# A change to a kernel

A Trainium2 kernel in raw Bass. Each change is traced through the code before it is run; then its result is given, and at the end why.

## The inputs

From the reference program:

~~~python
kernel_name = 'mk_cond_resid_d4_seqx_r4_10edf6'
~~~

The reference program's inputs, by name, type and shape:

~~~text
x: float32 [32, 64, 512]
itok_Bx257_0_4111: int32 [32, 257]
itok_B_37_3939: int32 [32]
itok_B_0_7: int32 [32]
itok_B_0_3: int32 [32]
itok_B_0_6: int32 [32]
L0_cond_Wq: float32 [512, 512]
L0_cond_Wk: float32 [256, 512]
L0_cond_Wv: float32 [256, 512]
L0_cond_Wo: float32 [512, 512]
L0_cond_q_norm_scale: float32 [64]
L0_cond_k_norm_scale: float32 [64]
L0_cond_k_blocks: float32 [4112, 4, 16, 64]
L0_cond_v_blocks: float32 [4112, 4, 16, 64]
L1_cond_weights: float32 [8, 64, 64]
L2_cond_W_base: float32 [512, 512]
L2_cond_Wt: float32 [512, 512]
L2_cond_A: float32 [4, 16, 512]
L2_cond_B_w: float32 [4, 512, 16]
L2_cond_Wp: float32 [512, 512]
L2_cond_scaling: float32 [4]
L3_cond_W: float32 [512, 512]
L3_cond_A: float32 [8, 16, 512]
L3_cond_Bm: float32 [8, 512, 16]
L3_cond_scalings: float32 [8]
~~~

## The kernel

This version passes the check below. Parts that the changes do not touch are left out, as marked.

~~~python
import concourse.bass as bass
from concourse import mybir
from contextlib import ExitStack
import numpy as np
NB, NT, D = 32, 64, 512
G, HD = 4, 64
BLOCK, WINDOW, NSLOT = 16, 256, 257
NPOOL = 16 * NSLOT
TILES = NB // 2
C = D // 128
WS = 21
NW = 5
WX = WS + NW
WK = WS * BLOCK
CH = 3
KP = WK // CH
SP_ = KP // BLOCK
NE2, NE3, RANK = 4, 8, 16
STAGES = 3
NONE = 1 << 20
NEG = 1.0e30
SHIFT = 271
WIN_COLS = 32 * WS
TABLE_ROWS = NB * NSLOT + WS - WS + 4
_WIDTHS = [[("ident", 128), ("inv", 32), ("tpos", 1), ("same_batch", 128), ("of3", NE3)],
           [("order", NW * NW * NB), ("off", 1), ("win", 1), ("toff", NW * BLOCK), ("code", 1), ("ones", NB)]]
CONST, NCONST = {}, [0, 0]
for _k in range(2):
    for _n, _w in _WIDTHS[_k]:
        CONST[_n] = (_k, NCONST[_k], _w)
        NCONST[_k] += _w
def constants():
    t = [np.zeros((rows, n), np.float32) for rows, n in zip((128, NB), NCONST)]
    def put(name, a):
        k, c, w = CONST[name]
        t[k][:a.shape[0], c:c + w] = a.reshape(a.shape[0], w)
    p = np.arange(128)
    put("ident", np.eye(128))
    inv = np.float32(1.0) / (np.float32(10000.0) ** (np.arange(32, dtype=np.float32) / np.float32(32)))
    put("inv", np.broadcast_to(inv.astype(np.float32), (128, 32)))
    put("tpos", (p % NT)[:, None])
    put("same_batch", (p[:, None] // 64 == p[None, :] // 64))
    put("of3", (p[:, None] // RANK == np.arange(NE3)[None, :]))
    b = np.arange(NB)
    j = np.arange(NW)
    put("order", (NW * (b[:, None, None, None] - b[None, None, None, :]) + j[None, :, None, None] - j[None, None, :, None] > 0))
    put("off", np.arange(BLOCK)[:, None])
    put("win", (NSLOT * b)[:, None])
    put("toff", np.broadcast_to(np.arange(NW * BLOCK), (NB, NW * BLOCK)))
    put("code", (NT * b + 1)[:, None])
    put("ones", np.ones((NB, NB)))
    i = np.arange(WK + SHIFT)
    behind = (p % NT)[:, None] - (i[None, :] - SHIFT)
    masks = np.where((behind >= 0) & (behind < WINDOW), 0.0, -NEG).astype(np.float32)
    return t[0], t[1], masks
def after(eng, sem, value):
    if value > 0:
        eng.wait_ge(sem, value)
def build(nc, xt, xtok, kvrows, wkv, wq, wo, qs, ks, w1, wbn, wt, a2t, b2t, wpt, s2, w3, a3t, b3t, s3,
          table, kvl, subj, ad2, ad3, const, constf, masks, out):
    f32, i32, f16, f32r = mybir.dt.float32, mybir.dt.int32, mybir.dt.float16, mybir.dt.float32r
    ALU, ACT, AX = mybir.AluOpType, mybir.ActivationFunctionType, mybir.AxisListType.X
    ctx = ExitStack()
    with ctx:
        def sb(name, shape, dt=f32):
            return ctx.enter_context(nc.sbuf_tensor(name, shape, dt))
        def sem(name):
            return ctx.enter_context(nc.semaphore(name))
        newkv = nc.dram_tensor("newkv", [NB * NT + 1, 2 * G * HD], f32).ap()
        newkv_t = newkv[1:NB * NT + 1, :].rearrange("(n p) f -> n p f", p=128)
        utab2 = nc.dram_tensor("utab2", [NE3 * NE2, 2, RANK, 512], f32).ap()
        utab3 = nc.dram_tensor("utab3", [NE3, 2, RANK, 512], f32).ap()
        ttab2 = nc.dram_tensor("ttab2", [NE2, 128, C, 2 * RANK], f32).ap()
        ttab3 = nc.dram_tensor("ttab3", [NE3, 128, C, 2 * RANK], f32).ap()
        wtab = nc.dram_tensor("wtab", [8, NT, NT], f32).ap()
        cst = [sb("cst", [128, NCONST[0]]), sb("cst_few", [NB, NCONST[1]])]
        def con(name, rows=128):
            k, c, w = CONST[name]
            return cst[k][0:rows, c:c + w]
# ... lines 80 to 85 left out
        w1tab = sb("w1tab", [NT, 8, 64])
        windows = sb("windows", [128, 4 * CH * 512])
        kv_s = [windows[0:KP, CH * 512 * i:CH * 512 * (i + 1)].rearrange("p (c n) -> p c n", c=CH) for i in range(4)]
        at = [0]
        def part(rows, words, dt=f32):
            v = windows[0:rows, at[0]:at[0] + words]
            at[0] += words
            return v if dt == f32 else v.bitcast(dt)
        same = part(NB, NW * WX * NB // 2, f16).rearrange("p (j n) -> p j n", j=NW)
        blkd = part(NB, WX * NB)
# ... lines 96 to 98 left out
        none = blkd[0:BLOCK, 0:WIN_COLS]
        assert at[0] <= 4 * CH * 512
        kvb = sb("kvb", [128, NB], i32)
        kvi = sb("kvi", [128, NB], i32)
# ... lines 103 to 109 left out
        costab = {"q": sb("qcos", [128, TILES, 64])}
        sintab = {"q": sb("qsin", [128, TILES, 64])}
        s2_s, s3_s = sb("s2_s", [128, 1]), sb("s3_s", [128, 1])
        kvc = sb("kvc", [NB, 2], i32)
        kvcf = sb("kvcf", [NB, 6])
        slots = sb("slots", [NB, 2], i32)
        blk_i = [sb(f"blk_i{i}", [NB, WS], i32) for i in range(2)]
        blk = sb("blk", [NB, WX])
        cover = sb("cover", [NB, NW * BLOCK], f16)
        code = sb("code", [NB, NW * BLOCK])
        wcode = sb("wcode", [NB, NW * BLOCK], f16)
        wt_tok = sb("wt_tok", [NB, NW * BLOCK])
        wt_ge = sb("wt_ge", [NB, NW * BLOCK])
        idx_all = sb("idx_all", [KP, 2 * CH, NB], i32)
        half = sb("half", [128, 8])
        xt_s = [sb(f"xt_s{i}", [128, C, 128]) for i in range(4)]
        xq_s = [sb(f"xq_{w}", [128, C, 128], f32r) for w in ("hi", "lo")]
        sq, t1, t2 = sb("sq", [128, 8, 64]), sb("t1", [128, 8, 64]), sb("t2", [128, 8, 64])
        ss, ms = sb("ss", [128, 8]), sb("ms", [128, 8])
        rstd = [sb(f"rstd{i}", [128, 8]) for i in range(2)]
        qrot = sb("qrot", [128, 512])
        qt_s = [sb(f"qt_s{i}", [128, 512]) for i in range(2)]
        negmax = sb("negmax", [128, G])
        psum_p = [sb(f"psum_p{i}", [128, G]) for i in range(2)]
        rinv = [sb(f"rinv{i}", [128, G]) for i in range(2)]
        w1i = [sb(f"w1i{i}", [128, 128]) for i in range(2)]
        stage = [sb(f"stage{i}", [128, 512]) for i in range(STAGES)]
        wbn_late = sb("wbn_late", [128, C * 512])
        wbn_s = wbn_late[:].rearrange("p (c n) -> p c n", c=C)
        w3_late = sb("w3_late", [128, C * 512])
        w3_s = w3_late[:].rearrange("p (c n) -> p c n", c=C)
        a2_s, b2_s = sb("a2_s", [128, C, 64]), sb("b2_s", [128, C, 64])
        a3_s, b3_s = sb("a3_s", [128, C, 128]), sb("b3_s", [128, 512])
        upt = sb("upt", [128, C, 2, 64])
        ct = sb("ct", [128, 64])
        wpt_late = sb("wpt_late", [128, C * 512])
        wpt_s = wpt_late[:].rearrange("p (c n) -> p c n", c=C)
        ctm = wpt_late[:, 0:512].rearrange("p (e r) -> p e r", e=NE3)
        u2f = wpt_late[:, 512:1024]
        u2c = [wpt_late[:, 1024 + 512 * i:1536 + 512 * i] for i in range(2)]
        early_ctx = ctx.enter_context(ExitStack())
        def early(name, shape, dt=f32):
            return early_ctx.enter_context(nc.sbuf_tensor(name, shape, dt))
        ang = early("ang", [128, TILES, 32])
        turns = early("turns", [128, TILES, 32])
        rest = early("rest", [128, TILES, 32])
        sinx = early("sinx", [128, TILES, 32])
        nsinx = early("nsinx", [128, TILES, 32])
        cosx = early("cosx", [128, TILES, 32])
        wkv_s = early("wkv_s", [128, C, 512])
        kvo = [early(f"kvo{i}", [128, 2, 512]) for i in range(2)]
        costab["k"], sintab["k"] = early("kcos", [128, TILES, 64]), early("ksin", [128, TILES, 64])
        wt_s = early("wt_s", [128, C, 512])
        early_ctx.close()
        prob = [sb(f"prob{i}", [128, G, WK]) for i in range(3)]
        kt_s = [[sb(f"kt_s{i}{p}", [128, WK]) for p in range(2)] for i in range(2)]
        pt_s = [sb(f"pt_s{i}", [KP, CH, 128]) for i in range(G)]
        mask = [sb(f"mask{i}", [128, WK]) for i in range(3)]
        ot_s = [sb(f"ot_{w}", [128, 4, 128], f32r) for w in ("hi", "lo")]
        x1 = wbn_late[:, 0:512]
        xtok_s = stage[0]
        x2_s = [sb(f"x2_{w}", [128, C, 128], f32r) for w in ("hi", "lo")]
        xo = [w3_late[:, 1024 + 512 * i:1536 + 512 * i] for i in range(2)]
        zm = w3_late[:, 0:128]
        tsel = [sb(f"tsel{i}", [128, C, 4, 2 * RANK], f32r) for i in range(2)]
        usel = [stage[1][:], wbn_late[:, 512:1024]]
        bank = [ctx.enter_context(nc.psum_tensor(f"bank{i}", [128, 512], f32)) for i in range(8)]
        sbk = bank[0:4]
        tb = bank[4:6]
        ob = bank[6]
        gb = bank[7]
        names = """l_const l_few l_kvc l_kv l_ad l_scale l_table l_wbn l_w3 l_low l_wt l_wpt l_low3 l_w1tab
            set_dve zeroed row0_stored slot_ready blk_ready blkd_ready blkrow_mm blkrow_ev covered same_ready later_ready
            lose_mm wcode_ready win_mm rows_ready idx_ready tab_ready scale_ready sin_done qtab_ready meta_ready w1_ident
            ka_mm k_sq k_vc k_ss k_ms k_rstd k_t2 k_n k_rot
            wb_ident w3_ident split_hi split_lo up_mm up_ev t2_mm t2_hi t2_ev t3_mm t3_hi t3_ev ct_mm ct_ev u2f_mm u2f_ev
            b3_scaled comb_mm comb_ev wf_mm wf_hi wf_ev u_stored
            l_xtok xq_hi xq_lo q_mm q_sq q_ss q_ms q_rstd q_t2 q_n q_rot qt_mm qt_ev
            kt_mm kt_ev s_mm negs_ready exp_done rinv_ready norm_done pt_mm pt_ev pv_mm ot_hi ot_lo
            wo_mm x1_ready l1_mm x2_hi x2_lo z_mm z_ready out_mm xo_ready""".split()
        S = {n: sem(n) for n in names}
        l_wkv = [sem(f"l_wkv{i}") for i in range(C)]
        l_stage = [sem(f"l_stage{i}") for i in range(STAGES)]
        l_xt = [sem(f"l_xt{i}") for i in range(4)]
        l_mask = [sem(f"l_mask{i}") for i in range(3)]
        l_w1 = [sem(f"l_w1{i}") for i in range(2)]
        l_sel = [sem(f"l_sel{i}") for i in range(2)]
        u2_stored = [sem(f"u2_stored{i}") for i in range(2)]
        kv_stored = [sem(f"kv_stored{i}") for i in range(2)]
        stored = [sem(f"stored{i}") for i in range(2)]
        kv_in = [sem(f"kv_in{i}") for i in range(4)]
        block = ctx.enter_context(nc.Block())
        splits = [(w[0][:, c], w[1][:, c], src[:, c]) for w, src in ((wq_s, wq), (wo_s, wo)) for c in range(C)]
        PAIRS = TILES // 2
        HW = WX * NB // 2
        HR = WIN_COLS // 2
        def x_count(t):
            return 1 if t == 0 else 4 + t // 4 + (1 if t % 4 else 0)
        def tables(eng, w):
            lo, hi = (nscale[w][:, 32 * a:32 * a + 32].unsqueeze(1).to_broadcast([128, TILES, 32]) for a in (0, 1))
            return [eng.tensor_tensor(costab[w][:, :, 0:32], cosx[:], lo, ALU.mult),
                    eng.tensor_tensor(costab[w][:, :, 32:64], cosx[:], hi, ALU.mult),
                    eng.tensor_tensor(sintab[w][:, :, 32:64], sinx[:], lo, ALU.mult),
                    eng.tensor_tensor(sintab[w][:, :, 0:32], nsinx[:], hi, ALU.mult)]
        def kbank(i):
            return [bank[2 * (i % 2)], bank[2 * (i % 2) + 1]]
        @block.sync
        def _(sp):
            sp.dma_start(xt_s[0][:], xt[0]).then_inc(l_xt[0], 16)
            for c in range(C):
                sp.dma_start(wkv_s[:, c], wkv[:, c]).then_inc(l_wkv[c], 16)
            for i in range(1, 4):
                sp.dma_start(xt_s[i][:], xt[i]).then_inc(l_xt[i], 16)
            for w, src in (("q", qs), ("k", ks)):
                sp.dma_start(nscale[w][:], src.partition_broadcast(128)).then_inc(S["l_scale"], 16)
            def store_pair(i):
                sp.wait_ge(S["k_rot"], i + 1)
                sp.wait_ge(S["k_vc"], i + 1)
                for a in range(2):
                    sp.dma_start(newkv_t[2 * i + a], kvo[i % 2][:, a]).then_inc(kv_stored[i % 2], 16)
            pieces = [(wt_s[:, c], wt[:, c], "l_wt") for c in range(C)]
            pieces += [(a2_s[:], a2t, "l_low"), (b2_s[:], b2t, "l_low")]
            pieces += [(wpt_s[:, c], wpt[:, c], "l_wpt") for c in range(C)]
            pieces += [(wbn_s[:, c], wbn[:, c], "l_wbn") for c in range(C)]
            pieces += [(a3_s[:], a3t, "l_low3"), (b3_s[:], b3t, "l_low3")]
            pieces += [(w3_s[:, c], w3[:, c], "l_w3") for c in range(C)]
            each = -(-len(pieces) // PAIRS)
            def load_split(k):
                sp.dma_start(stage[k % STAGES][:], splits[k][2]).then_inc(l_stage[k % STAGES], 16)
            def spread_rows():
                sp.wait_ge(S["rows_ready"], 1)
                for s in range(SP_):
                    sp.dma_start(idx_all[BLOCK * s:BLOCK * s + BLOCK].rearrange("p (k c) b -> p k c b", k=2),
                                 rows.rearrange("p k (c s b) -> p k c s b", c=CH, s=SP_)[:, :, :, s, :]).then_inc(S["idx_ready"], 16)
            for k in range(2):
                load_split(k)
# ... lines 246 to 260 left out
            def load_x(t):
                if t < 4:
                    sp.wait_ge(S["ka_mm"], TILES)
                else:
                    sp.wait_ge(S["xq_lo"], t - 3)
                sp.dma_start(xt_s[t % 4][:], xt[t]).then_inc(l_xt[t % 4], 16)
            def load_mask(b):
                after(sp, S["negs_ready"], 4 * (b - 2))
                o = sp.value_load(offi[0:1, b:b + 1], min_val=0, max_val=SHIFT)
                sp.dma_start(mask[b % 3][:], masks[:, bass.ds(o, WK)]).then_inc(l_mask[b % 3], 16)
# ... lines 271 to 291 left out
            def store_out(t):
                sp.wait_ge(S["xo_ready"], t + 1)
                sp.dma_start(out[t], xo[t % 2]).then_inc(stored[t % 2], 16)
# ... lines 295 to 311 left out
            for j in range(NE3 // 2):
                sp.wait_ge(S["comb_ev"], j + 1)
                for h in range(2):
                    sp.dma_start(utab2[8 * j:8 * j + 8, h], u2c[j % 2]).then_inc(u2_stored[j % 2], 16)
            sp.wait_ge(S["u_stored"], 16 * 5)
            sp.wait_ge(S["split_lo"], len(splits))
            for i in range(2):
                sp.wait_ge(u2_stored[i], 64)
            for k in range(NB):
                t = k // 2
# ... lines 322 to 334 left out
        def _(pool):
            P = nc.gpsimd
# ... lines 337 to 341 left out
            P.memset(psum_p[0][:], 0.0).then_inc(S["zeroed"], 1)
            pool.wait_ge(S["zeroed"], 1)
            P.dma_start(newkv[0:1, :], qt_s[1][127:128]).then_inc(S["row0_stored"], 16)
            pool.wait_ge(S["slot_ready"], 1)
            for i in range(2):
                P.indirect_dma_start(blk_i[i][:], None, table, bass.IndirectOffsetOnAxis(ap=slots[:, i:i + 1], axis=0),
                                     bounds_check=NB * NSLOT + 3, oob_is_err=False).then_inc(S["l_table"], 16)
            pool.wait_ge(S["l_table"], 32)
            P.tensor_copy(blk[:, 0:WS], blk_i[0][:])
            P.tensor_copy(blk[:, WS:WX], blk_i[1][:, 0:NW]).then_inc(S["blk_ready"], 1)
            pool.wait_ge(S["blk_ready"], 1)
            pool.wait_ge(S["l_const"], 16)
            P.tensor_tensor(blkd.rearrange("p (s b) -> p s b", b=NB), blk[:].unsqueeze(2).to_broadcast([NB, WX, NB]),
                            con("ident", NB)[:, 0:NB].unsqueeze(1).to_broadcast([NB, WX, NB]), ALU.mult).then_inc(S["blkd_ready"], 1)
            def root(w, value, i):
                pool.wait_ge(S[w + "_ms"], value)
                P.tensor_tensor(rstd[i][:], ms[:], half[:], ALU.pow).then_inc(S[w + "_rstd"], 1)
            def split_low(k):
                pool.wait_ge(S["split_hi"], k + 1)
                P.tensor_tensor(splits[k][1], stage[k % STAGES][:], splits[k][0].bitcast(f32), ALU.subtract).then_inc(S["split_lo"], 1)
            root("k", 1, 0)
            pool.wait_ge(S["blkrow_ev"], 2)
            for j in range(NW - 2, NW):
                last = P.tensor_scalar(same[:, j, :], blkrow, blk[:, WS + j:WS + j + 1], None, ALU.is_equal)
            last.then_inc(S["same_ready"], 1)
            root("k", 2, 0)
            pool.wait_ge(S["scale_ready"], 1)
            pool.wait_ge(S["sin_done"], 1)
            tables(P, "q")[-1].then_inc(S["qtab_ready"], 1)
            split_low(0)
            root("k", 3, 0)
            split_low(1)
            split_low(2)
            root("k", 4, 0)
            split_low(3)
            root("k", 5, 0)
            split_low(4)
            root("q", 1, 1)
            root("k", 6, 0)
            split_low(5)
            def gather(b, new):
                if new:
                    pool.wait_ge(kv_in[b % 4], 96 * (b // 4) + 48)
                for c in range(CH):
                    P.indirect_dma_start(
                        kv_s[b % 4][:, c, :], None, newkv if new else kvrows,
                        bass.IndirectOffsetOnAxis(ap=idx_all[:, new * CH + c, b:b + 1], axis=0),
                        bounds_check=NB * NT if new else NPOOL * BLOCK - 1, oob_is_err=False,
                    ).then_inc(kv_in[b % 4], 16)
            pool.wait_ge(S["idx_ready"], 16 * SP_)
            for b in range(2):
                gather(b, 0)
            root("k", 7, 0)
            split_low(6)
            root("k", 8, 0)
            split_low(7)
            pool.wait_ge(S["row0_stored"], 16)
            for i in range(2):
                pool.wait_ge(kv_stored[i], 32 * (PAIRS // 2))
            gather(0, 1)
            gather(2, 0)
            gather(1, 1)
            gather(3, 0)
            gather(2, 1)
            for k in range(NB):
                if k >= 1 and k + 2 < NB:
                    gather(k + 2, 1)
                if k >= 1 and k + 3 < NB:
                    pool.wait_ge(S["pv_mm"], k)
                    gather(k + 3, 0)
                if k % 2 == 0 and k // 2 + 1 < TILES:
                    root("q", k // 2 + 2, 1)
        @block.scalar
        def _(act):
            A = nc.scalar
            act.dma_start(kvb[:], kvl.partition_broadcast(128)).then_inc(S["l_kv"], 16)
            act.dma_start(cst[0][:], const).then_inc(S["l_const"], 16)
            act.dma_start(cst[1][:], constf).then_inc(S["l_few"], 16)
            for d, s in ((subj_s, subj), (ad2_s, ad2), (ad3_s, ad3)):
                act.dma_start(d[:], s.rearrange("(a b) -> a b", a=1)).then_inc(S["l_ad"], 16)
            act.dma_start(s2_s[:], s2).then_inc(S["l_ad"], 16)
            act.dma_start(s3_s[:], s3).then_inc(S["l_ad"], 16)
            act.dma_start(w1tab[:], w1.rearrange("s c d -> c s d")).then_inc(S["l_w1tab"], 16)
            def xq_high(t):
                act.wait_ge(l_xt[t % 4], 16 * x_count(t))
                after(act, S["q_mm"], t)
                A.activation(xq_s[0][:], xt_s[t % 4][:], ACT.Copy).then_inc(S["xq_hi"], 1)
            xq_high(0)
            act.wait_ge(S["tab_ready"], 1)
            A.activation(sinx[:], rest[:], ACT.Sin)
            A.activation(nsinx[:], rest[:], ACT.Sin, scale=-1.0)
            A.activation(cosx[:], turns[:], ACT.Sin).then_inc(S["sin_done"], 1)
            def key_pair(i):
                act.wait_ge(S["ka_mm"], 2 * i + 2)
                after(act, S["k_ss"], i)
                for a in range(2):
                    last = A.activation(sq[:, 4 * a:4 * a + 4], kbank(i)[a][:, 0:256].rearrange("p (g d) -> p g d", g=G), ACT.Square)
                last.then_inc(S["k_sq"], 1)
                after(act, kv_stored[i % 2], 32 * (i // 2))
                for a in range(2):
                    last = A.activation(kvo[i % 2][:, a, 256:512], kbank(i)[a][:, 256:512], ACT.Copy)
                last.then_inc(S["k_vc"], 1)
            def split_high(k):
                act.wait_ge(l_stage[k % STAGES], 16 * (k // STAGES + 1))
                A.activation(splits[k][0], stage[k % STAGES][:], ACT.Copy).then_inc(S["split_hi"], 1)
            def evac(dst, src, ready, done, value=1):
                act.wait_ge(S[ready], value)
                A.activation(dst, src, ACT.Copy).then_inc(S[done], 1)
            key_pair(0)
            for i in range(2):
# ... lines 452 to 474 left out
            def keys_ev(b):
                for p in range(2):
                    act.wait_ge(S["kt_mm"], 2 * b + p + 1)
                    after(act, S["s_mm"], 4 * (b - 2) + 2 * p + 2)
                    A.activation(kt_s[b % 2][p][:], sbk[p][:, 0:WK], ACT.Copy).then_inc(S["kt_ev"], 1)
            def exps(b, g):
                act.wait_ge(S["negs_ready"], 4 * b + g + 1)
                after(act, S["norm_done"], 4 * (b - 2) + g + 1)
                pr = prob[b % 3][:, g, :]
                A.activation(pr, pr, ACT.Exp, bias=negmax[:, g:g + 1], scale=-1.0,
                             accum_out=psum_p[b % 2][:, g:g + 1]).then_inc(S["exp_done"], 1)
            def probs_ev(b, g):
                act.wait_ge(S["pt_mm"], 4 * b + g + 1)
                after(act, S["pv_mm"], b)
                A.activation(pt_s[g][:], tb[g % 2][0:KP, 0:CH * 128].rearrange("p (c q) -> p c q", c=CH),
                             ACT.Copy).then_inc(S["pt_ev"], 1)
            def attn_high(t):
                act.wait_ge(S["pv_mm"], 2 * t + 2)
                after(act, S["wo_mm"], t)
                A.activation(ot_s[0][:].rearrange("p k (u t) -> p u k t", u=2), ob[:].rearrange("p (u k t) -> p u k t", u=2, k=4),
                             ACT.Copy).then_inc(S["ot_hi"], 1)
            def query_square(t):
                act.wait_ge(S["q_mm"], t + 1)
                after(act, S["q_ss"], t)
                if t == 1:
                    act.wait_ge(S["k_ss"], PAIRS)
                A.activation(sq[:], gb[:].rearrange("p (h d) -> p h d", h=8), ACT.Square).then_inc(S["q_sq"], 1)
            def queries_ev(t):
                act.wait_ge(S["qt_mm"], t + 1)
                after(act, S["s_mm"], 8 * (t - 1))
                A.activation(qt_s[t % 2][:], sbk[2][:], ACT.Copy).then_inc(S["qt_ev"], 1)
            def mixed_high(t):
                act.wait_ge(S["l1_mm"], t + 1)
                after(act, S["out_mm"], t)
                A.activation(x2_s[0][:], gb[:].rearrange("p (c t) -> p c t", c=C), ACT.Copy).then_inc(S["x2_hi"], 1)
            def out_ev(t):
                act.wait_ge(S["out_mm"], t + 1)
                after(act, stored[t % 2], 16 * (t // 2))
                A.activation(xo[t % 2], gb[:], ACT.Copy).then_inc(S["xo_ready"], 1)
            def fold_high(k):
                act.wait_ge(S["wf_mm"], k + 1)
                A.activation(wf_s[0][:, k], (gb if k else ob)[:], ACT.Copy).then_inc(S["wf_hi"], 1)
            queries_ev(0)
            evac(t3tab[:, :, :, 0].rearrange("p e c r -> p c e r"), tb[1][:].rearrange("p (c e r) -> p c e r", c=C, e=NE3), "t3_mm", "t3_hi")
# ... lines 519 to 525 left out
            for k in range(NB):
                t, n = k // 2, k + 1
                if k % 2 == 0:
# ... lines 529 to 544 left out
                    if k == 0:
                        fold_high(1)
                else:
                    if n < NB:
                        keys_ev(n)
# ... lines 550 to 574 left out
        def _(dve):
            V = nc.vector
            n_set = [0]
            def link(ins):
                n_set[0] += 1
                ins.then_inc(S["set_dve"], 1)
                dve.wait_ge(S["set_dve"], n_set[0])
            dve.wait_ge(S["l_kvc"], 16)
            link(V.tensor_scalar(kvc[:, 1:2], kvc[:, 0:1], 4, None, ALU.arith_shift_right))
            V.tensor_copy(kvcf[:, 1:2], kvc[:, 0:1])
            link(V.tensor_copy(kvcf[:, 0:1], kvc[:, 1:2]))
# ... lines 586 to 592 left out
            dve.wait_ge(S["l_const"], 16)
            V.tensor_scalar(kvi[:], kvb[:], 4, None, ALU.arith_shift_right)
            V.tensor_copy(pos[0:64, :], kvb[0:64].rearrange("p (n u) -> p n u", u=2)[:, :, 0])
            V.tensor_copy(kvf[:], kvb[:])
            link(V.tensor_copy(pos[64:128, :], kvb[64:128].rearrange("p (n u) -> p n u", u=2)[:, :, 1]))
            V.tensor_copy(k0f[:], kvi[:])
            link(V.tensor_scalar(pos[:], pos[:], con("tpos"), None, ALU.add))
            inv = con("inv").unsqueeze(1).to_broadcast([128, TILES, 32])
            link(V.tensor_tensor(ang[:], pos[:].unsqueeze(2).to_broadcast([128, TILES, 32]), inv, ALU.mult))
            MAGIC = 1.5 * 2.0 ** 23
            link(V.tensor_scalar(turns[:], ang[:], float(1.0 / (2.0 * np.pi)), MAGIC, ALU.mult, ALU.add))
            link(V.tensor_scalar(turns[:], turns[:], -MAGIC, None, ALU.add))
            c1 = 6.28125
            c2 = float(np.float32(np.round((2 * np.pi - c1) * 2.0 ** 22) / 2.0 ** 22))
# ... lines 607 to 614 left out
            V.tensor_tensor(xq_s[1][:], xt_s[0][:], xq_s[0][:].bitcast(f32), ALU.subtract).then_inc(S["xq_lo"], 1)
            link(V.tensor_scalar(wt_tok[:], con("toff", NB), kvcf[:, 5:6], None, ALU.subtract))
            link(V.tensor_scalar(wt_ge[:], wt_tok[:], 0.0, None, ALU.is_ge))
            link(V.scalar_tensor_tensor(cover[:], wt_tok[:], float(NT), wt_ge[:], ALU.is_lt, ALU.mult))
            V.scalar_tensor_tensor(code[:], wt_tok[:], con("code", NB), cover[:], ALU.add, ALU.mult).then_inc(S["covered"], 1)
            dve.wait_ge(S["l_scale"], 32)
            V.tensor_scalar(nscale["q"][:], nscale["q"][:], 1.0, None, ALU.add)
            V.tensor_scalar(nscale["k"][:], nscale["k"][:], 1.0, None, ALU.add).then_inc(S["scale_ready"], 1)
            dve.wait_ge(S["scale_ready"], 1)
            dve.wait_ge(S["sin_done"], 1)
# ... lines 625 to 653 left out
            for j in range(NW - 2):
                last = V.tensor_scalar(same[:, j, :], blkrow, blk[:, WS + j:WS + j + 1], None, ALU.is_equal)
            link(last)
            dve.wait_ge(S["same_ready"], 1)
            V.tensor_tensor(later, same[:, :, WIN_COLS:], con("order", NB).rearrange("p (j e) -> p j e", j=NW),
                            ALU.mult).then_inc(S["later_ready"], 1)
# ... lines 660 to 664 left out
            for i in range(2):
# ... lines 666 to 671 left out
                link(V.scalar_tensor_tensor(has, blkrow[0:BLOCK, h], float(BLOCK), has, ALU.mult, ALU.add))
                last = V.tensor_scalar(rows[:, 0, h], has, con("off", BLOCK), None, ALU.add)
            last.then_inc(S["rows_ready"], 1)
            key_pair(3)
            link(V.tensor_scalar(w0f[:], k0f[:], -16.0, 0.0, ALU.add, ALU.max))
            link(V.scalar_tensor_tensor(w0f[:], w0f[:], 16.0, kvf[:], ALU.mult, ALU.subtract))
            V.tensor_scalar(offi[:], w0f[:], float(SHIFT), None, ALU.add).then_inc(S["meta_ready"], 1)
            dve.wait_ge(S["l_ad"], 16 * 5)
            V.tensor_copy(adf[:, 0, :], ad2_s[:])
# ... lines 681 to 685 left out
            def query_first(t):
                dve.wait_ge(S["q_sq"], t + 1)
                dve.wait_ge(S["k_rot"], min(5 + 3 * t, PAIRS))
                after(dve, S["q_rot"], t)
                src = gb[:].rearrange("p (h d) -> p h d", h=8)
                cos, sin = (x["q"][:, t:t + 1, :] for x in (costab, sintab))
                V.tensor_tensor(t1[:], src, cos.to_broadcast([128, 8, 64]), ALU.mult)
                V.tensor_tensor(t2[:, :, 0:32], src[:, :, 32:64], sin[:, :, 0:32].to_broadcast([128, 8, 32]), ALU.mult)
                V.tensor_tensor(t2[:, :, 32:64], src[:, :, 0:32], sin[:, :, 32:64].to_broadcast([128, 8, 32]), ALU.mult).then_inc(S["q_t2"], 1)
            def query_sums(t):
                V.reduce_sum(ss[:], sq[:], AX).then_inc(S["q_ss"], 1)
                dve.wait_ge(S["q_ss"], t + 1)
                V.tensor_scalar(ms[:], ss[:], 1.0 / HD, 1e-6, ALU.mult, ALU.add).then_inc(S["q_ms"], 1)
                dve.wait_ge(S["q_t2"], t + 1)
                V.tensor_tensor(t1[:], t1[:], t2[:], ALU.add).then_inc(S["q_n"], 1)
            def query_last(t):
                after(dve, S["qt_mm"], t)
                dve.wait_ge(S["q_rstd"], t + 1)
                dve.wait_ge(S["q_n"], t + 1)
                V.tensor_tensor(qrot[:].rearrange("p (h d) -> p h d", h=8), t1[:],
                                rstd[1][:].unsqueeze(2).to_broadcast([128, 8, 64]), ALU.mult).then_inc(S["q_rot"], 1)
# ... lines 707 to 723 left out
            dve.wait_ge(S["l_low3"], 32)
            V.tensor_scalar(b3_s[:], b3_s[:], s3_s[:], None, ALU.mult).then_inc(S["b3_scaled"], 1)
            key_pair(7)
            def low(hi, dst, src, ready, value, done):
                dve.wait_ge(S[ready], value)
                V.tensor_tensor(dst, src, hi.bitcast(f32), ALU.subtract).then_inc(S[done], 1)
            def xq_low(t):
                low(xq_s[0][:], xq_s[1][:], xt_s[t % 4][:], "xq_hi", t + 1, "xq_lo")
# ... lines 732 to 739 left out
            def soft(b, g):
                dve.wait_ge(l_mask[b % 3], 16 * (b // 3 + 1))
                dve.wait_ge(S["s_mm"], 4 * b + g + 1)
                after(dve, S["exp_done"], 4 * (b - 1) + g + 1)
                after(dve, S["pt_mm"], 4 * (b - 3) + g + 1)
                V.tensor_tensor_reduce(out=prob[b % 3][:, g, :], in0=sbk[g][:, 0:WK], in1=mask[b % 3][:],
                                       scale=-1.0 / 16, scalar=3.0e38, op0=ALU.add, op1=ALU.min,
                                       accum_out=negmax[:, g:g + 1]).then_inc(S["negs_ready"], 1)
            def scale(b, p):
                dve.wait_ge(S["exp_done"], 4 * b + 2 * p + 2)
                V.reciprocal(rinv[b % 2][:, 2 * p:2 * p + 2], psum_p[b % 2][:, 2 * p:2 * p + 2]).then_inc(S["rinv_ready"], 1)
                dve.wait_ge(S["rinv_ready"], 2 * b + p + 1)
                for g in (2 * p, 2 * p + 1):
                    pr = prob[b % 3][:, g, :]
                    V.tensor_scalar(pr, pr, rinv[b % 2][:, g:g + 1], None, ALU.mult).then_inc(S["norm_done"], 1)
            def attn_low(t):
                low(ot_s[0][:].rearrange("p k (u t) -> p u k t", u=2), ot_s[1][:].rearrange("p k (u t) -> p u k t", u=2),
                    ob[:].rearrange("p (u k t) -> p u k t", u=2, k=4), "ot_hi", t + 1, "ot_lo")
            def residual(t):
                dve.wait_ge(S["wo_mm"], t + 1)
                dve.wait_ge(S["l_xtok"], 16 * (t + 1))
                V.tensor_tensor(x1, gb[:], xtok_s[:], ALU.add).then_inc(S["x1_ready"], 1)
            def mixed_low(t):
                low(x2_s[0][:], x2_s[1][:], gb[:].rearrange("p (c t) -> p c t", c=C), "x2_hi", t + 1, "x2_lo")
            def ranks(t):
                dve.wait_ge(S["z_mm"], t + 1)
                V.tensor_tensor(zm, sbk[2][:, 0:128], con("same_batch"), ALU.mult).then_inc(S["z_ready"], 1)
            def fold_low(k):
                low(wf_s[0][:, k], wf_s[1][:, k], (gb if k else ob)[:], "wf_hi", k + 1, "wf_ev")
            def combine(j):
                dve.wait_ge(S["comb_mm"], j + 1)
                dve.wait_ge(S["u2f_ev"], 1)
                after(dve, u2_stored[j % 2], 32 * (j // 2))
                V.scalar_tensor_tensor(u2c[j % 2], tb[j % 2][:], s2_s[:], u2f, ALU.mult, ALU.add).then_inc(S["comb_ev"], 1)
            for g in range(G):
# ... lines 775 to 780 left out
            for k in range(NB):
                t, n = k // 2, k + 1
                if k % 2 == 0:
# ... lines 784 to 797 left out
                    if k == 0:
                        fold_low(1)
                else:
                    if t >= 1:
                        mixed_low(t - 1)
# ... lines 803 to 818 left out
            ranks(TILES - 1)
        @block.tensor
        def _(pe):
            mm = nc.tensor.matmul
            def dense(to, lhs, rhs):
                for c in range(C):
                    last = mm(to, lhs(c), rhs(c), start=(c == 0), stop=(c == C - 1))
                return last
            def dense3(to, lhs, rhs, more=False):
                for c in range(C):
                    for a, b in ((0, 0), (0, 1), (1, 0)):
                        last = mm(to, lhs(a, c), rhs(b, c), start=(c == 0 and a == b), stop=(c == C - 1 and a == 1 and not more))
                return last
            def key_tile(n):
                i = n // 2
                pe.wait_ge(l_xt[n % 4], 16 * (n // 4 + 1))
                if n % 2 == 0:
                    after(pe, S["k_vc"], i - 1)
                    after(pe, S["k_t2"], i - 1)
                to = kbank(i)[n % 2]
                for c in range(C):
                    if n == 0:
                        pe.wait_ge(l_wkv[c], 16)
                    last = mm(to[:], xt_s[n % 4][:, c, :], wkv_s[:, c, :], start=(c == 0), stop=(c == C - 1))
                last.then_inc(S["ka_mm"], 1)
            def queries(t):
                pe.wait_ge(S["xq_lo"], t + 1)
                after(pe, S["xo_ready"], t - 2)
                if t == 1:
                    pe.wait_ge(S["u2f_ev"], 1)
                if t == 2:
                    pe.wait_ge(S["wf_ev"], C)
                dense3(gb[:], lambda p, c: xq_s[p][:, c, :], lambda p, c: wq_s[p][:, c, :]).then_inc(S["q_mm"], 1)
            def queries_t(t):
                pe.wait_ge(S["q_rot"], t + 1)
                after(pe, S["z_ready"], t - 2)
                after(pe, S["negs_ready"], min(8 * t, 4 * NB))
                o = sbk[2][:].rearrange("p (a v q t) -> p a q v t", a=2, v=2, q=2)
                for k in range(4):
                    last = nc.tensor.transpose(o[:, k // 2, k % 2], qrot[:, 128 * k:128 * k + 128], ident)
                last.then_inc(S["qt_mm"], 1)
            for n in range(4):
# ... lines 861 to 863 left out
            for i in range(2):
                last = mm(bank[4 + i][0:NB, 0:HW], con("ones", NB), blkd[:, HW * i:HW * i + HW], start=True, stop=True)
            last.then_inc(S["blkrow_mm"], 1)
            for n in range(4, 8):
# ... lines 868 to 870 left out
            for j in range(NW):
                for k in range(NW):
                    last = mm(bank[6][0:NB, BLOCK * j:BLOCK * j + BLOCK], later[:, k, NB * j:NB * j + NB],
                              cover[:, BLOCK * k:BLOCK * k + BLOCK], start=(k == 0), stop=(k == NW - 1))
            last.then_inc(S["lose_mm"], 1)
# ... lines 876 to 879 left out
            for i in range(2):
                for j in range(NW):
                    last = mm(bank[4 + i][0:BLOCK, 0:HR], wcode[:, BLOCK * j:BLOCK * j + BLOCK], same[:, j, HR * i:HR * i + HR],
                              start=(j == 0), stop=(j == NW - 1))
            last.then_inc(S["win_mm"], 1)
            pe.wait_ge(S["split_lo"], C)
            queries(0)
            for n in range(10, TILES):
                key_tile(n)
            def turned(to, w, r, n):
                for k in range(C):
                    last = dense(to[:, n * k:n * k + n], lambda c: w[:, c, 128 * k:128 * k + 128], lambda c: r[:, c, :])
                return last
            pe.wait_ge(S["l_wpt"], 16 * C)
            pe.wait_ge(S["l_low"], 32)
            pe.wait_ge(S["rows_ready"], 1)
            turned(bank[4], wpt_s, b2_s, 64).then_inc(S["up_mm"], 1)
            pe.wait_ge(S["l_wt"], 16 * C)
            turned(bank[5], wt_s, a2_s, 64).then_inc(S["t2_mm"], 1)
            queries_t_free = S["k_t2"]
            pe.wait_ge(queries_t_free, PAIRS)
            pe.wait_ge(S["k_vc"], PAIRS)
            queries_t(0)
            pe.wait_ge(S["up_ev"], 1)
            pe.wait_ge(S["l_low3"], 32)
            dense(bank[4][:, 0:64], lambda c: a3_s[:, c, :], lambda c: upt[:, c, 0, :]).then_inc(S["ct_mm"], 1)
            pe.wait_ge(S["wb_ident"], 1)
            pe.wait_ge(S["t2_ev"], 1)
            turned(bank[5], wbn_s, a3_s, 128).then_inc(S["t3_mm"], 1)
            pe.wait_ge(S["w3_ident"], 1)
            pe.wait_ge(S["q_t2"], 1)
            pe.wait_ge(S["q_sq"], 1)
            dense(gb[:], lambda c: upt[:, c].rearrange("p e r -> p (e r)"), lambda c: w3_s[:, c, :]).then_inc(S["u2f_mm"], 1)
            def combined(j):
                pe.wait_ge(S["ct_ev"], 2)
                pe.wait_ge(S["b3_scaled"], 1)
                pe.wait_ge(S["t3_ev"], 1)
                after(pe, S["comb_ev"], j - 1)
                mm(tb[j % 2][:], ctm[:, 2 * j:2 * j + 2, :], b3_s[:], start=True, stop=True).then_inc(S["comb_mm"], 1)
            def fold(k):
                after(pe, S["wf_ev"], k)
                if k == 1:
                    pe.wait_ge(S["q_t2"], 2)
                    pe.wait_ge(S["q_sq"], 2)
                dense((gb if k else ob)[:], lambda c: wbn_s[:, c, 128 * k:128 * k + 128], lambda c: w3_s[:, c, :]).then_inc(S["wf_mm"], 1)
            def keys_t(b):
                pe.wait_ge(kv_in[b % 4], 96 * (b // 4 + 1))
                after(pe, S["negs_ready"], 4 * b)
                for p in range(2):
                    for c in range(CH):
                        last = nc.tensor.transpose(sbk[p][:, KP * c:KP * c + KP], kv_s[b % 4][:, c, 128 * p:128 * p + 128],
                                                   ident[0:KP, 0:KP])
                    last.then_inc(S["kt_mm"], 1)
            def scores(b):
                t, u = b // 2, b % 2
                pe.wait_ge(S["qt_ev"], t + 1)
                if u == 0:
                    after(pe, S["z_ready"], t - 2)
                pe.wait_ge(S["kt_ev"], 2 * b + 2)
                after(pe, S["negs_ready"], 4 * b)
                for g in range(G):
                    p, h = g // 2, g % 2
                    r = slice(64 * h, 64 * h + 64)
                    cols = slice(256 * p + 128 * u, 256 * p + 128 * u + 128)
                    mm(sbk[g][:, 0:WK], qt_s[t % 2][r, cols], kt_s[b % 2][p][r, :], start=True, stop=True).then_inc(S["s_mm"], 1)
            def probs_t(b, g):
                pe.wait_ge(S["norm_done"], 4 * b + g + 1)
                after(pe, S["pt_ev"], 4 * b + g - 1)
                for c in range(CH):
                    last = nc.tensor.transpose(tb[g % 2][0:KP, 128 * c:128 * c + 128], prob[b % 3][:, g, KP * c:KP * c + KP], ident)
                last.then_inc(S["pt_mm"], 1)
            def values(b):
                t, u = b // 2, b % 2
                after(pe, S["ot_lo"], t)
                for p in range(2):
                    pe.wait_ge(S["pt_ev"], 4 * b + 2 * p + 2)
                    for c in range(CH):
                        for h in range(2):
                            g = 2 * p + h
                            col = 256 * u + 128 * p
                            last = mm(ob[64 * h:64 * h + 64, col:col + 128], kv_s[b % 4][:, c, 256 + 64 * g:320 + 64 * g],
                                      pt_s[g][:, c, :], start=(c == 0), stop=(c == CH - 1))
                last.then_inc(S["pv_mm"], 1)
            def project(t):
                pe.wait_ge(S["ot_lo"], t + 1)
                after(pe, S["q_t2"], min(t + 3, TILES))
                after(pe, S["q_sq"], min(t + 3, TILES))
                after(pe, S["xo_ready"], t)
                dense3(gb[:], lambda p, c: ot_s[p][:, c, :], lambda p, c: wo_s[p][:, c, :]).then_inc(S["wo_mm"], 1)
            def mix(t):
                pe.wait_ge(S["x1_ready"], t + 1)
                pe.wait_ge(l_w1[t % 2], 32 * (t // 2 + 1))
                for c in range(C):
                    last = mm(gb[:, 128 * c:128 * c + 128], x1[:, 128 * c:128 * c + 128], w1i[t % 2][:], start=True, stop=True)
                last.then_inc(S["l1_mm"], 1)
            def base(t):
                pe.wait_ge(S["x2_lo"], t + 1)
                dense3(gb[:], lambda p, c: x2_s[p][:, c, :], lambda p, c: wf_s[p][:, c, :], more=True)
            def ranks(t, b):
                pe.wait_ge(l_sel[t % 2], 128 * (t // 2 + 1))
                pe.wait_ge(S["x2_lo"], t + 1)
                after(pe, S["negs_ready"], min(4 * b + 3, 4 * NB))
                for a in range(2):
                    for c in range(C):
                        last = mm(sbk[2][:, 0:128], tsel[t % 2][:, c].rearrange("p v r -> p (v r)"), x2_s[a][:, c, :],
                                  start=(a == 0 and c == 0), stop=(a == 1 and c == C - 1))
                last.then_inc(S["z_mm"], 1)
            def up(t):
                pe.wait_ge(S["z_ready"], t + 1)
                mm(gb[:], zm, usel[t % 2][:, :], start=False, stop=True).then_inc(S["out_mm"], 1)
            keys_t(0)
            scores(0)
            for j in range(NE3 // 2):
                combined(j)
            fold(0)
            for k in range(NB):
                t, n = k // 2, k + 1
                if n < NB:
                    keys_t(n)
                if k % 2 == 0:
                    if t + 1 < TILES:
# ... lines 1001 to 1013 left out
                    values(k)
                else:
                    if t >= 1:
                        mix(t - 1)
# ... lines 1018 to 1040 left out
def kernel(x, itok_Bx257_0_4111, itok_B_37_3939, itok_B_0_7, itok_B_0_3, itok_B_0_6,
# ... lines 1042 to 1046 left out
    def chunks(a):
        a = np.asarray(a)
        return np.ascontiguousarray(a.reshape(-1, 128, a.shape[1]).transpose(1, 0, 2))
# ... lines 1050 to 1056 left out
    arrays = dict(
        xt=np.ascontiguousarray(xf.reshape(TILES, 128, C, 128).transpose(0, 3, 2, 1)),
        xtok=np.ascontiguousarray(xf),
        kvrows=rows,
        wkv=chunks(np.concatenate([np.asarray(L0_cond_Wk), np.asarray(L0_cond_Wv)], axis=0).T),
        wq=chunks(wq.transpose(0, 1, 3, 2, 4).reshape(D, 512)),
# ... lines 1063 to 1070 left out
        s2=np.tile(np.repeat(np.asarray(L2_cond_scaling), RANK), 2)[:, None],
        w3=chunks(np.asarray(L3_cond_W).T),
        a3t=chunks(np.asarray(L3_cond_A).reshape(NE3 * RANK, D).T),
        b3t=np.ascontiguousarray(np.asarray(L3_cond_Bm).transpose(0, 2, 1).reshape(NE3 * RANK, D)),
        s3=np.repeat(np.asarray(L3_cond_scalings), RANK)[:, None],
        table=np.lib.stride_tricks.sliding_window_view(
            np.concatenate([np.asarray(itok_Bx257_0_4111).reshape(-1), np.zeros(WS + 3, np.int32)]), WS),
# ... lines 1078 to 1083 left out
    args = {n: nc.dram_tensor(n + "_dram", a.shape, mybir.dt.from_np(a.dtype), kind="ExternalInput").ap()
            for n, a in arrays.items()}
    out = nc.dram_tensor("out_dram", (TILES, 128, D), mybir.dt.float32, kind="ExternalOutput").ap()
# ... lines 1087 to 1090 left out
~~~

## The check

Each version is built for the chip and then run in the instruction-level simulator with its race detector on. The run must end, and the outputs must be finite and agree with the reference within bounds. A version can fail by a data race, a semaphore race, a deadlock, NaN or inf, wrong values, a read of memory that it has not written, or a refusal by the build. The simulator fills memory that was never written with NaN and refuses most reads of bytes that still belong to an earlier tile.

## Change 1, to the kernel above

~~~diff
--- before.py
+++ after.py
@@ -17,6 +17,7 @@
 SP_ = KP // BLOCK
 NE2, NE3, RANK = 4, 8, 16
 STAGES = 3
+WINDOWS = 5
 NONE = 1 << 20
 NEG = 1.0e30
 SHIFT = 271
@@ -147,6 +148,7 @@
         ctm = wpt_late[:, 0:512].rearrange("p (e r) -> p e r", e=NE3)
         u2f = wpt_late[:, 512:1024]
         u2c = [wpt_late[:, 1024 + 512 * i:1536 + 512 * i] for i in range(2)]
+        kv_s.append(wpt_late[0:KP, 0:CH * 512].rearrange("p (c n) -> p c n", c=CH))
         early_ctx = ctx.enter_context(ExitStack())
         def early(name, shape, dt=f32):
             return early_ctx.enter_context(nc.sbuf_tensor(name, shape, dt))
@@ -197,7 +199,7 @@
         u2_stored = [sem(f"u2_stored{i}") for i in range(2)]
         kv_stored = [sem(f"kv_stored{i}") for i in range(2)]
         stored = [sem(f"stored{i}") for i in range(2)]
-        kv_in = [sem(f"kv_in{i}") for i in range(4)]
+        kv_in = [sem(f"kv_in{i}") for i in range(WINDOWS)]
         block = ctx.enter_context(nc.Block())
         splits = [(w[0][:, c], w[1][:, c], src[:, c]) for w, src in ((wq_s, wq), (wo_s, wo)) for c in range(C)]
         PAIRS = TILES // 2
@@ -380,35 +382,40 @@
             root("k", 6, 0)
             split_low(5)
             def gather(b, new):
+                i = b % WINDOWS
                 if new:
-                    pool.wait_ge(kv_in[b % 4], 96 * (b // 4) + 48)
+                    pool.wait_ge(kv_in[i], 96 * (b // WINDOWS) + 48)
                 for c in range(CH):
                     P.indirect_dma_start(
-                        kv_s[b % 4][:, c, :], None, newkv if new else kvrows,
+                        kv_s[i][:, c, :], None, newkv if new else kvrows,
                         bass.IndirectOffsetOnAxis(ap=idx_all[:, new * CH + c, b:b + 1], axis=0),
                         bounds_check=NB * NT if new else NPOOL * BLOCK - 1, oob_is_err=False,
-                    ).then_inc(kv_in[b % 4], 16)
+                    ).then_inc(kv_in[i], 16)
             pool.wait_ge(S["idx_ready"], 16 * SP_)
-            for b in range(2):
-                gather(b, 0)
+            gather(0, 0)
             root("k", 7, 0)
             split_low(6)
+            gather(1, 0)
             root("k", 8, 0)
             split_low(7)
+            gather(2, 0)
             pool.wait_ge(S["row0_stored"], 16)
             for i in range(2):
                 pool.wait_ge(kv_stored[i], 32 * (PAIRS // 2))
             gather(0, 1)
-            gather(2, 0)
+            gather(3, 0)
             gather(1, 1)
-            gather(3, 0)
             gather(2, 1)
             for k in range(NB):
                 if k >= 1 and k + 2 < NB:
                     gather(k + 2, 1)
-                if k >= 1 and k + 3 < NB:
-                    pool.wait_ge(S["pv_mm"], k)
-                    gather(k + 3, 0)
+                if k + 4 < NB:
+                    if k == 0:
+                        for i in range(2):
+                            pool.wait_ge(u2_stored[i], 64)
+                    else:
+                        pool.wait_ge(S["pv_mm"], k)
+                    gather(k + 4, 0)
                 if k % 2 == 0 and k // 2 + 1 < TILES:
                     root("q", k // 2 + 2, 1)
         @block.scalar
@@ -923,11 +930,11 @@
                     pe.wait_ge(S["q_sq"], 2)
                 dense((gb if k else ob)[:], lambda c: wbn_s[:, c, 128 * k:128 * k + 128], lambda c: w3_s[:, c, :]).then_inc(S["wf_mm"], 1)
             def keys_t(b):
-                pe.wait_ge(kv_in[b % 4], 96 * (b // 4 + 1))
+                pe.wait_ge(kv_in[b % WINDOWS], 96 * (b // WINDOWS + 1))
                 after(pe, S["negs_ready"], 4 * b)
                 for p in range(2):
                     for c in range(CH):
-                        last = nc.tensor.transpose(sbk[p][:, KP * c:KP * c + KP], kv_s[b % 4][:, c, 128 * p:128 * p + 128],
+                        last = nc.tensor.transpose(sbk[p][:, KP * c:KP * c + KP], kv_s[b % WINDOWS][:, c, 128 * p:128 * p + 128],
                                                    ident[0:KP, 0:KP])
                     last.then_inc(S["kt_mm"], 1)
             def scores(b):
@@ -957,7 +964,7 @@
                         for h in range(2):
                             g = 2 * p + h
                             col = 256 * u + 128 * p
-                            last = mm(ob[64 * h:64 * h + 64, col:col + 128], kv_s[b % 4][:, c, 256 + 64 * g:320 + 64 * g],
+                            last = mm(ob[64 * h:64 * h + 64, col:col + 128], kv_s[b % WINDOWS][:, c, 256 + 64 * g:320 + 64 * g],
                                       pt_s[g][:, c, :], start=(c == 0), stop=(c == CH - 1))
                 last.then_inc(S["pv_mm"], 1)
             def project(t):
~~~

### Trace

1. The diff, in order.
 - `WINDOWS = 5` is a new constant.
 - `kv_s.append(wpt_late[0:KP, 0:CH * 512]...)` adds a fifth window over columns 0..1535 of `wpt_late`.
 - `kv_in` grows from 4 to 5 semaphores.
 - `gather` indexes slot and semaphore with `b % WINDOWS`.
 - The Pool preamble is reordered: `gather(0,0)`, root 7, split 6, `gather(1,0)`, root 8, split 7, `gather(2,0)`, the waits, `gather(0,1)`, `gather(3,0)`, `gather(1,1)`, `gather(2,1)`.
 - The Pool loop issues `gather(k + 4, 0)`. At k = 0 it waits on `u2_stored`, and later on `pv_mm`.
 - `keys_t` and `values` use `% WINDOWS`.

2. Shape and room of the new window. WK = 21 * 16 = 336, KP = 112, CH * 512 = 1536. `wpt_late` is [128, 2048] f32, so the view has 112 partitions by [3, 512] and stays inside. It starts at partition 0, like the other windows, and PE reads SBUF legally. No SBUF allocation is added. `kv_s` is a list, and `wpt_late` is defined before the append.

3. What else lives in those bytes? `wpt_s` covers the whole tensor. `ctm` is columns 0..511, `u2f` 512..1023, `u2c[0]` 1024..1535, and `u2c[1]` 1536..2047. The new window overlays `ctm`, `u2f` and `u2c[0]`. Each must be dead before `gather(4, 0)`.

4. Is `u2_stored[i] >= 64` the end of those uses? SP runs j = 0..3 and issues two stores per j, each presumably +16 by its printed `.then_inc(u2_stored[j % 2], 16)`. For j = 0 and 2, `u2_stored[0]` reaches 64; for j = 1 and 3, `u2_stored[1]` reaches 64. The full count therefore needs all four stores of each parity, and the Trainium skill states that only a DMA's full increment means its data has landed. The stores' reads of `u2c` are over by then.

5. `u2f` is read by DVE in `combine(j)`, which increments `comb_ev`. SP waits `comb_ev >= j + 1` before each store, so 64 on both semaphores implies `comb_ev` 4, and all reads of `u2f` are complete. `ctm` is read by PE in `combined(j)`, which increments `comb_mm`; `combine(j)` waits for `comb_mm >= j + 1`. Thus the fourth matmul precedes the fourth combine, store and gather. The earlier `wpt_s` read is the `up_mm` matmul group, ahead of `combined` on PE, whose matmuls complete in order. The printed uses of `wpt_late` all close before the gather.

6. Could the new k = 0 wait deadlock? Pool has already issued windows 0, 1 and 2 in both parts, plus the old part of window 3. PE runs `keys_t(0)`, `scores(0)`, then `combined(0..3)`. `keys_t(0)` needs `kv_in[0] >= 96`, which is 48 + 48 from gathers issued beforehand. Does `comb_ev` need Pool work behind the wait, namely `root("q", 2, 1)` or later gathers? `q_ms` 2 comes from `query_sums(1)`, which follows `queries(1)` on PE, behind all four `combined` calls and `fold(0)`. `combine` itself waits only `comb_mm`, `u2f_ev` and an older `u2_stored`. `u2f_ev` follows `u2f_mm`, which needs `q_t2` 1 and `q_sq` 1, not root 2. The DVE call sites (lines 775 to 780) and SP lines 295 to 311 are left out. No printed line makes a cycle.

7. Slot reuse. At k = 1, `gather(5, 0)` goes to slot 0, and the wait is `pv_mm >= 1`, after `values(0)`. At k = 10, `gather(14, 0)` uses slot 4, whose owner was window 9; `pv_mm >= 10` means `values(9)` is complete. At k = 27, `gather(31, 0)` uses slot 1, owner 26, and `pv_mm >= 27` covers it. In general slot (k + 4) % 5 equals (k - 1) % 5. `keys_t` of the owner is earlier on PE than its `values`. The reuse distance is right.

8. Counts on `kv_in`. For b = 14, i = 4 and b // 5 = 2: the new part waits 192 + 48 = 240, and `keys_t(14)` waits 288. Windows 4 and 9 contribute 96 each, so 192 stands before window 14 starts. Its old part brings 240, its new part 288. Window 19 may add only after `pv_mm >= 15`, hence after `keys_t(14)` has passed its wait. Window 9's 192 had been awaited by PE before `pv_mm` 10, so no foreign increment can fill a wait. For b = 31, b // 5 = 6: 576 + 48 = 624, then 672; slot 1 holds b = 1, 6, 11, 16, 21, 26, 31, seven users, 7 * 96 = 672. Exact.

9. Is every window gathered once per part, old before new? Old: 0, 1, 2, 3, then k + 4 for k = 0..27 gives 4..31. New: 0, 1, 2, then k + 2 for k = 1..29 gives 3..31. `gather(6, 1)` at k = 4 follows `gather(6, 0)` at k = 2. `gather(3, 1)` at k = 1 follows the preamble's old part. No wait on a later Pool instruction arises.

10. The preamble moves `gather(2, 0)` ahead of `row0_stored` and `kv_stored`. Does it lose an ordering it needed? It reads `kvrows`, an input, so `newkv` is not involved. It writes `windows` columns 3072..4607, which alias the tables built with `part` (lines 96 to 98 left out). The remaining guard is `idx_ready` at 16 * 7: all seven DMAs reading `rows` have landed. They follow `rows_ready`, which follows DVE's use of `has` and `blkrow`. The `win_mm` matmuls that consume `same` and `wcode` feed those rows, and `later` is consumed before `wcode`. The same guard already freed windows 0 and 1. `gather(3, 0)` keeps its place after the waits. All `newkv` gathers stay behind them.

11. `gather(1, 0)` now sits after root 7 and split 6, neither of which reads a window. Their inputs `k_ms` and `split_hi` do not depend on gathers. The delay only postpones window 1.

12. The gathers skip out-of-bounds rows, so could a row of the new window be unwritten? Any row skipped by both parts would keep prior contents. `wpt_late` was fully loaded from `wpt` across 128 partitions, so the bytes are written and finite. The index formation is partly left out, but it is shared with the four other windows and untouched.

13. Near the end, Pool stops waiting on `pv_mm` after k = 27 where it formerly went to 28. The remaining new gathers 30 and 31 wait on their own `kv_in`, and `root("q", ...)` waits `q_ms`. Nothing that remains after k = 27 depends on the removed wait.

14. Weighing: the riskiest access is `gather(4, 0)` into `wpt_late`, closed by `pool.wait_ge(u2_stored[i], 64)` through `comb_ev` and `comb_mm`. The residual risk is a use of `wpt_late` or a wait in the unprinted SP, DVE or ACT lines. The forecast is that the version runs clean.

Verdict before the run: it passes the check (chance of passing: 87 in 100).

### Result

The version passed the check. It also gave the right result on a Trainium2 chip.

## Why change 1 passed

A near version failed with a data race:

~~~text
RaceCondition: Single-core race (core 0)
WRITE(windows) without proper synchronization with prior op WRITE(windows) that updates kv_in0 to 16, but this WRITE only waited on kv_in0 >= 0. Both are SDMA packets (numbered per (queue, engine) ring, over the whole run, in the order their producers registered them): prior is packets on SWDGE queue 0 (qPoolDynamic) engines 0,1,2,3,4,5,6,7,8,9,10,11,12,13,14,15 (#4 on engine 0); current is packets on SWDGE queue 0 (qPoolDynamic) engines 0,1,2,3,4,5,6,7,8,9,10,11,12,13,14,15 (#10 on engine 0): same ring (engine 0), but no packet from #4 up to (not including) #10 carries DMB or WB, and a bit on [cut]
[cut]
~~~

From that version to this one (the hunks that bear on the fault; 5 others are left out):

~~~diff
--- before.py
+++ after.py
@@ -381,31 +383,38 @@
             split_low(5)
             def gather(b, new):
+                i = b % WINDOWS
+                if new:
+                    pool.wait_ge(kv_in[i], 96 * (b // WINDOWS) + 48)
                 for c in range(CH):
                     P.indirect_dma_start(
-                        kv_s[b % 4][:, c, :], None, newkv if new else kvrows,
+                        kv_s[i][:, c, :], None, newkv if new else kvrows,
                         bass.IndirectOffsetOnAxis(ap=idx_all[:, new * CH + c, b:b + 1], axis=0),
                         bounds_check=NB * NT if new else NPOOL * BLOCK - 1, oob_is_err=False,
-                    ).then_inc(kv_in[b % 4], 16)
+                    ).then_inc(kv_in[i], 16)
             pool.wait_ge(S["idx_ready"], 16 * SP_)
-            for b in range(2):
-                gather(b, 0)
+            gather(0, 0)
             root("k", 7, 0)
             split_low(6)
+            gather(1, 0)
             root("k", 8, 0)
             split_low(7)
+            gather(2, 0)
             pool.wait_ge(S["row0_stored"], 16)
             for i in range(2):
                 pool.wait_ge(kv_stored[i], 32 * (PAIRS // 2))
             gather(0, 1)
-            gather(2, 0)
+            gather(3, 0)
             gather(1, 1)
-            gather(3, 0)
             gather(2, 1)
             for k in range(NB):
                 if k >= 1 and k + 2 < NB:
                     gather(k + 2, 1)
-                if k >= 1 and k + 3 < NB:
-                    pool.wait_ge(S["pv_mm"], k)
-                    gather(k + 3, 0)
+                if k + 4 < NB:
+                    if k == 0:
+                        for i in range(2):
+                            pool.wait_ge(u2_stored[i], 64)
+                    else:
+                        pool.wait_ge(S["pv_mm"], k)
+                    gather(k + 4, 0)
                 if k % 2 == 0 and k // 2 + 1 < TILES:
                     root("q", k // 2 + 2, 1)
~~~

The new part of a window has the same `kv_s[i]` view as destination as the old part, so for the race detector `gather(b, 1)` must not start before the old part's three DMAs have landed. `pool.wait_ge(kv_in[i], 96 * (b // WINDOWS) + 48)` ensures this: 3 * 16 = 48 above the 96 per earlier user of the slot. For window 14 that is 192 + 48 = 240.

The near version's `gather` has no such wait. Its message names two writes of `windows`, the prior one bringing `kv_in0` to 16, the current one having waited on `kv_in0 >= 0`. That fits `gather(0, 0)`, c = 0, against `gather(0, 1)`, likely c = 0: six DMAs (windows 0 and 1, old parts) lie from #4 to #10. Both are on the same ring, which gives no order. The Trainium skill's DMA page says the same: only the full completion count shows that an earlier write has landed. The near version was not run on a chip.

The other place is `gather(4, 0)` into `wpt_late`. `u2_stored` at 64 on both semaphores means four combines and eight stores are over, so `ctm`, `u2f` and `u2c[0]` are dead. Later slots are freed by `pv_mm >= k`, since window k + 4 replaces window k - 1.

The trace in hindsight. The forecast was right. Step 8 decided it, with the counts 240, 288, 624 and 672, all of which recount; step 9 adds the old-before-new order. Step 14 ranked `gather(4, 0)` as riskiest and did not state that the two parts of one window have the same destination view, which is what the near version left without a wait. Steps 6, 10 and 12 rested partly on left-out lines: the SP and DVE call sites, the `part` tables, the index formation. The simulator pass settles the doubts about a deadlock at the `u2_stored` wait and about unordered reuse of `windows` and `wpt_late` there; the chip run gave the right result.

To carry over. When gathers into rotating windows are renumbered, check that a second DMA writing the same bytes waits for the first one's full completion count at the new slot count, since sharing a queue does not order them. When a window is laid over other tensors, check that the first gather waits for their last reader.
